# A change to a kernel

A Trainium2 kernel in raw Bass. Each change is traced through the code before it is run; then its result is given, and at the end why.

## The reference

~~~python
import numpy as np
import jax
import jax.numpy as jnp
def _softmax(x, axis=-1):
    return jax.nn.softmax(x, axis=axis)
def _gelu(x):
    return jax.nn.gelu(x, approximate=True)
def _silu(x):
    return jax.nn.silu(x)
def _sigmoid(x):
    return jax.nn.sigmoid(x)
def _layernorm(x, axis=-1, eps=1e-05):
    m = jnp.mean(x, axis=axis, keepdims=True)
    v = jnp.var(x, axis=axis, keepdims=True)
    return (x - m) / jnp.sqrt(v + eps)
def _scatter_add(tgt, idx, src, axis=0):
    return tgt.at[idx].add(src)
def _segment_sum(src, seg, n):
    return jax.ops.segment_sum(src, seg, n)
kernel_name = 'mk_adaln_d1_jaxref_r4_bd6188'
def setup_inputs(seed: int=0):
    np.random.seed(seed)
    _w = jnp.asarray
    def _L0_attn_setup():
        import jax, jax.numpy as jnp
        import numpy as np
        D_MODEL = 256
        N_HEADS = 16
        SEQ_LEN = 512
        BATCH = 4
        D_HEAD = D_MODEL // N_HEADS
        key = jax.random.key(seed)
        ks = jax.random.split(key, 5)
        s = 1.0 / np.sqrt(D_MODEL)
        x = jax.random.normal(ks[0], (BATCH, SEQ_LEN, D_MODEL), dtype=jnp.float32)
        W_qkv = jax.random.uniform(ks[1], (3 * D_MODEL, D_MODEL), jnp.float32, -s, s)
        b_qkv = jax.random.uniform(ks[2], (3 * D_MODEL,), jnp.float32, -s, s)
        W_o = jax.random.uniform(ks[3], (D_MODEL, D_MODEL), jnp.float32, -s, s)
        b_o = jax.random.uniform(ks[4], (D_MODEL,), jnp.float32, -s, s)
        return {'x': x, 'W_qkv': W_qkv, 'b_qkv': b_qkv, 'W_o': W_o, 'b_o': b_o}
    _L0_attn_in = _L0_attn_setup()
    def _L0_ffn_setup():
        import jax, jax.numpy as jnp
        import numpy as np
        D_MODEL, D_FF, N_EXPERTS, TOP_K = (256, 512, 8, 2)
        B, S = (2, 512)
        key = jax.random.key(seed)
        k1, k2, k3, k4 = jax.random.split(key, 4)
        scale = 0.02
        return {'x': jax.random.normal(k1, (B, S, D_MODEL), dtype=jnp.float32), 'gate_w': jax.random.normal(k2, (D_MODEL, N_EXPERTS), dtype=jnp.float32) * scale, 'w1': jax.random.normal(k3, (N_EXPERTS, D_MODEL, D_FF), dtype=jnp.float32) * scale, 'w2': jax.random.normal(k4, (N_EXPERTS, D_FF, D_MODEL), dtype=jnp.float32) * scale}
    _L0_ffn_in = _L0_ffn_setup()
    _L0_c = _w((lambda *s: np.random.randn(*s).astype(np.float32) * 0.05)(4, 256))
    _L0_wmod = _w((lambda *s: np.random.randn(*s).astype(np.float32) * 0.05)(256, 6 * 256) * 256 ** (-0.5))
    _d = {'L0_attn_x': _L0_attn_in['x'], 'L0_attn_W_qkv': _L0_attn_in['W_qkv'], 'L0_attn_b_qkv': _L0_attn_in['b_qkv'], 'L0_attn_W_o': _L0_attn_in['W_o'], 'L0_attn_b_o': _L0_attn_in['b_o'], 'L0_ffn_gate_w': _L0_ffn_in['gate_w'], 'L0_ffn_w1': _L0_ffn_in['w1'], 'L0_ffn_w2': _L0_ffn_in['w2'], 'L0_c': _L0_c, 'L0_wmod': _L0_wmod}
    _x0 = _d['L0_attn_x']
    _d['L0_attn_x'] = jax.random.normal(jax.random.fold_in(jax.random.key(seed), 1), (4, 1024, 256), dtype=_x0.dtype)
    del _x0
    return _d
def reference(L0_attn_x, L0_attn_W_qkv, L0_attn_b_qkv, L0_attn_W_o, L0_attn_b_o, L0_ffn_gate_w, L0_ffn_w1, L0_ffn_w2, L0_c, L0_wmod):
    def _L0_attn_ref(x, W_qkv, b_qkv, W_o, b_o):
        import jax, jax.numpy as jnp
        import numpy as np
        D_MODEL = 256
        N_HEADS = 16
        SEQ_LEN = 512
        BATCH = 4
        D_HEAD = D_MODEL // N_HEADS
        b, t, d = x.shape
        qkv = x @ W_qkv.T + b_qkv
        qkv = qkv.reshape(b, t, 3, N_HEADS, D_HEAD)
        Q, K, V = jnp.moveaxis(qkv, 2, 0)
        Q = Q.transpose(0, 2, 1, 3)
        K = K.transpose(0, 2, 1, 3)
        V = V.transpose(0, 2, 1, 3)
        scores = jnp.einsum('bhqd,bhkd->bhqk', Q, K) / np.sqrt(D_HEAD)
        causal = jnp.triu(jnp.full((t, t), -jnp.inf, dtype=scores.dtype), k=1)
        attn = jax.nn.softmax(scores + causal, axis=-1)
        O = jnp.einsum('bhqk,bhkd->bhqd', attn, V)
        O = O.transpose(0, 2, 1, 3).reshape(b, t, d)
        return O @ W_o.T + b_o
    def _L0_ffn_ref(x, gate_w, w1, w2):
        import jax, jax.numpy as jnp
        import numpy as np
        D_MODEL, D_FF, N_EXPERTS, TOP_K = (256, 512, 8, 2)
        B, S = (2, 512)
        router_logits = jnp.einsum('bsd,de->bse', x, gate_w)
        top_logits, top_idx = jax.lax.top_k(router_logits, TOP_K)
        top_w = jax.nn.softmax(top_logits, axis=-1)
        combine = jnp.sum(jax.nn.one_hot(top_idx, N_EXPERTS, dtype=x.dtype) * top_w[..., None], axis=-2)
        h = jax.nn.silu(jnp.einsum('bsd,edf->ebsf', x, w1))
        y = jnp.einsum('ebsf,efd->ebsd', h, w2)
        out = jnp.einsum('ebsd,bse->bsd', y, combine)
        return out
    x = L0_attn_x
    mod = (_silu(L0_c) @ L0_wmod).reshape(L0_c.shape[0], 6, 1, -1)
    sa, ca, ga, sb, cb, gb = (mod[:, 0], mod[:, 1], mod[:, 2], mod[:, 3], mod[:, 4], mod[:, 5])
    ga = (2 * (ga >= 0) - 1) * jnp.maximum(jnp.abs(ga), 0.25)
    gb = (2 * (gb >= 0) - 1) * jnp.maximum(jnp.abs(gb), 0.25)
    h = _layernorm(x, axis=-1) * (1 + ca) + sa
    x = x + ga * _L0_attn_ref(h, L0_attn_W_qkv, L0_attn_b_qkv, L0_attn_W_o, L0_attn_b_o)
    h = _layernorm(x, axis=-1) * (1 + cb) + sb
    x = x + gb * _L0_ffn_ref(h, L0_ffn_gate_w, L0_ffn_w1, L0_ffn_w2)
    return x
_drawn_inputs = setup_inputs
def setup_inputs(seed=0):
    import zlib
    import numpy as np
    out = dict(_drawn_inputs(seed))
    spreads = {}
    factors = {'L0_attn_W_qkv': 7.467,
     'L0_attn_b_qkv': 8.0,
     'L0_attn_W_o': 5.903,
     'L0_attn_b_o': 21.513,
     'L0_ffn_gate_w': 4.912,
     'L0_ffn_w1': 4.274,
     'L0_ffn_w2': 4.233,
     'L0_c': 3.062,
     'L0_wmod': 3.011}
    for name, (base, spread) in spreads.items():
        noise = np.random.default_rng([zlib.crc32(name.encode()), seed]).standard_normal(out[name].shape)
        drawn = base * np.exp(spread * noise) if base else spread * noise
        out[name] = jnp.asarray(drawn.astype(out[name].dtype))
    for name, factor in factors.items():
        out[name] = (out[name] * factor).astype(out[name].dtype)
    return out
~~~

## The kernel

This version passes the check below. Parts that the changes do not touch are left out, as marked.

~~~python
import struct
from contextlib import ExitStack
import concourse.bass as bass
from concourse import mybir
F32 = mybir.dt.float32
FR = mybir.dt.float32r
BF16 = mybir.dt.bfloat16
I32 = mybir.dt.int32
U32 = mybir.dt.uint32
ACT = mybir.ActivationFunctionType
ALU = mybir.AluOpType
AX = mybir.AxisListType
B, T, D, H = 4, 1024, 256, 16
NT = T // 128
E, FF = 8, 512
NG = 4 * B
NEG = -1.0e30
EPS = 1e-5
NW = 24
LAG = 3
TWO_MINUS_ONES = struct.unpack("<f", struct.pack("<I", 0xBF80BF80))[0]
WARM = 16
SLOTS = 5
SEGS = ((0, 3), (3, 4))
NF = (B * T * 2 + E * 127) // 128
NA = -(-((B - 1) * T * 2 - E * 127) // 128)
NL = (B - 1) * T * 2 // 128 + E
PAIRS = (6, 16)
RANGE = ((0, NL), (NA, NF))
EMPTY = 128 * (NF - NA)
def maxima_of(tiles):
    blocks = []
    for h in range(4):
        for q in tiles:
            blocks += [(h, q, 0, 4, False), (h, q, 4, q + 1, True)] if q >= 4 else [(h, q, 0, q + 1, True)]
    return blocks
MAXES_0 = maxima_of(range(4)) + maxima_of(range(4, 8))
MAXES_G = maxima_of(range(8))
NM0 = len(maxima_of(range(4)))
NM = len(MAXES_G)
LEAD = 34
CROW = 1.5
AHEAD = (17, 5)
MOD2_AT = -20
NEXT_QK = (-32, -36, -29, -22)
QK_AT = (9, 11, 18.5, 20.5)
SD1_AT, REP2_AT = -9, -5
SCORES = [(f, j, p) for f in range(2) for j in range(4 * f + 4) for p in range(2)]
def maxima(g):
    return MAXES_G if g else MAXES_0
def ahead(g, f):
    return 0 if g else AHEAD[f]
ROWS = [(which, n, part) for which, parts in enumerate(((0, 0, 0, 1, 1, 2), (0, 1, 2, 0, 1, 0)))
        for part in range(3) for n in range(6) if parts[n] == part]
def slot_of(g):
    return (g - (NG - 3)) % 3
def is_cut(n):
    f, j, _ = SCORES[n]
    return j >= 4 * f
def schedule():
    order, at, now = [], {}, [0]
    def run(parts):
        for n, (delay, step) in enumerate(parts):
            if delay and n:
                at.setdefault(now[0] + delay, []).insert(0, [(0, step)] + parts[n + 1:])
                return
            order.append(step)
    def place(w, k, parts):
        at.setdefault(NW * w + k, []).append(parts)
    def stats(b):
        return ([(min(n, 1), ("stat", b, n)) for n in range(NT)]
                + [(0.5, ("rstd", 1, b, n, 2)) for n in range(16)])
    def opening():
        def split(half):
            return [(kind, 0, which, half) for which in range(2) for kind in ("qk", "qk_hi", "qk_lo")]
        stat = [("stat", 0, n) for n in range(NT)]
        first, second = split(0), split(1)
        steps = stat[:4] + [("root", 0, 0), ("norm", 0, 0, 0), ("norm", 0, 0, 1), stat[4], ("mod",), ("clear",), ("tr", 0, 0, 0), ("trd",)]
        steps += stat[5:] + [first[0], ("root", 0, 1), *first[1:3], ("norm", 0, 1, 0), *first[3:], ("norm", 0, 1, 1)]
        steps += [("v", 0, 0), ("v", 0, 1), ("sd", 0, 0), ("rep", 0, 0)]
        steps += [("stat", 1, n) for n in range(NT)] + [("tr", 0, 0, 1), ("tr", 0, 1, 1)] + second
        steps += [("v", 0, 2), ("v", 0, 3), ("sd", 0, 1), ("rep", 0, 1)]
        return steps + [("root", 1, 2)]
    def ln2(b, wait=3, pace=1, rest=0.5, n4=4):
        parts, d = [(0, ("x2", b))], 0
        for n in range(NT):
            parts.append((d, ("stat2", b, n)))
            d = 1 if n % pace == pace - 1 else 0
        parts += [(d if n == 0 else rest if n % (n4 if pace > 1 else 1) == 0 else 0, ("rstd", 2, b, n, 2)) for n in range(16)]
        return parts + [(1 if tp else wait, ("h2", b, tp)) for tp in range(4)] + [(1, ("h2st", b))]
    def recip(u, wait=11):
        return [(0, ("lsum", u)), (wait, ("recip", u)), (1, ("lrec", u)), (1, ("lrep", u))]
    def logits(b, tp, rest=0.5):
        return [(0, ("lgt", b, tp)), (1, ("lg", b, tp)), (rest, ("top", b, tp, 0)), (rest, ("top", b, tp, 1))]
    def route(s, rest, many=1):
        return [(0 if n % many else rest, ("route", s, n)) for n in range(NR)]
    def table(s, at, rest, late):
        steps, places = seg_tiles(s) * 2 // PAIRS[s], []
        for c in range(steps):
            places.append((at + 4 * rest * c, [(rest if n else 0, ("hot", s, c, n)) for n in range(2)]))
            places.append((at + 4 * rest * c + 3 * rest + late, [(0, ("tok", s, c))]))
        places.append((at + 4 * rest * steps + late, [(rest, ("table", s, n)) for n in range(5)]))
        return places
    def combine(n):
        return [(0, ("comb", n)), (0.5, ("out_st", n))]
    def one(*step):
        return [(0, step)]
    nw = NW
# ... lines 109 to 111 left out
    for b in range(B):
        w = 4 * b - 3
        if b:
            for half in range(2):
                for k, step in zip((0, 1, 2.5, 3.5), (("norm", b, half, 0), ("norm", b, half, 1), ("tr", b, 0, half), ("tr", b, 1, half))):
                    place(w, 5 * half + k, [(0, step)])
            for tp in range(4):
                place(w + 1, 2 + 2 * tp, one("v", b, tp))
        if b > 1:
            place(w - 1, 4, stats(b))
        for tp in range(4):
            place((2, 3, 6, 10)[b], 4 + tp if b == 1 else 18 + 1.5 * tp, one("bias", b, tp))
    for u in range(2 * B):
        for n in range(4 if u else 0):
            which, half = n // 2, n % 2
            if u == 1:
                place(0, NEXT_QK[n] - 1, one("qka", u, which, half))
            place(*((0, NEXT_QK[n]) if u == 1 else (2 * u - 3, QK_AT[n])), [(0, ("qk", u, which, half)), (1, ("qk_hi", u, which, half)), (2, ("qk_lo", u, which, half))])
        if u:
            place(*((0, SD1_AT) if u == 1 else (2 * u - 3, 24)), one("sd", u, 2))
        if u < 2 * B - 1:
            place(2 * u + 2, 7, [(0, ("lsum", u)), (4, ("recip", u)), (1, ("lrec", u)), (2, ("lrep", u))])
            place(*((2 * u + 2, 17) if u < 6 else (NG - 1, 6.5)), one("div", u))
# ... lines 135 to 139 left out
        for tp, k in enumerate((20, 22, 23, 25)):
# ... lines 141 to 143 left out
        for tp in range(4):
            place(4 * b + 8, 9 + 2 * tp, logits(b, tp))
    place(NG - 3, 4, ln2(B - 2, 2, 2))
    for tp in range(4):
# ... lines 148 to 182 left out
        fill = []
# ... lines 184 to 186 left out
        score = (w, k) if 1 <= w < NG else None
# ... lines 188 to 211 left out
    def place(k, parts):
        at.setdefault(k, []).append(parts)
    place(0, recip(2 * B - 1, 1))
    place(4, one("div", 2 * B - 1))
    for tp in range(4):
        place(5 + tp, one("out", B - 1, tp))
    place(9, ln2(B - 1, 1, 4, 1, 6))
    for tp in range(4):
# ... lines 220 to 254 left out
def seg_tiles(s):
    return (SEGS[s][1] - SEGS[s][0]) * NT
ROUTE = ((5, 1, 3, 3, 2, 4, 2, 4, 4, 4, 5), (5, 1, 4, 4, 4, 5, 2, 4, 4, 5, 6))
NR = len(ROUTE[0])
RING = 10
def gat_ring(n):
    return n % RING if n < 3 * NT else RING + n - 3 * NT
SIGNALS = {
# ... lines 263 to 282 left out
    "max": {"m": 1, "mx": 1},
    "cmax": {"cp": 1},
    "crow": {"px": 1, "ct": 1, "cd": 16, "crow_a": lambda g, f: 16 * (f == 0), "crow": lambda g, f: 16 * (f > 0)},
    "score": {"st": 1, "exp": 1},
    "pv": {"pv": 1, "os": lambda g, f, j: int(j == 4 * f + 3)},
    "od": {"od0": lambda g: 80 * (g % 2 == 0), "od1": lambda g: 80 * (g % 2)},
    "lsum": {"lsum": 16},
# ... lines 290 to 323 left out
    "out_st": {f"o{i}": (lambda n, i=i: 16 * (gat_ring(n) == i)) for i in range(RING + NT)},
}
FIRST = {"c0": 16, "gbb": 16 * B, "wm0": 16, "wm1": 16, "ld_xa": 16, "ld_x0": 16, "ld_x1": 16, "ld_x2": 16, "ld_x3": 16, "ld_w": 16, "ld_bq": 16, "ld_o": 48, "ld_gw": 16,
         "ld_io": 32, "const": 13, "tok0": 1, "cu0": 7, "neg": 3, "neg_p": 4, "cs": 1, "po0": 1}
PX_READER = {"mod": ("mod", 1), "mod2": ("mod2", 1), "gates": ("gt", 1), "tr": ("hT", 1), "trd": ("mod", 1), "v": ("v", 1), "qk": ("sf", 1),
             "crow": ("ct", 1), "bvo": ("bvo", 1), "out": ("oa", 1), "lgt": ("h2t", 1), "lg": ("lg", 1), "route": ("route", 1), "tok": ("tok", 1)}
EARLY = {("tr", 0, 0, 0): 0, ("trd",): 1, ("qk", 0, 0, 0): 3, ("qk", 0, 1, 0): 4, ("tr", 0, 0, 1): 2, ("tr", 0, 1, 1): 5,
         ("qk", 0, 0, 1): 0, ("qk", 0, 1, 1): 1, ("v", 0, 0): 3, ("v", 0, 1): 4, ("v", 0, 2): 5, ("v", 0, 3): 2}
XN_LAST = {"tr": "px", "gates": "gd", "out": "om", "lg": "px"}
class Signal:
    def __init__(self, sem):
        self.sem, self.n, self.before, self.after = sem, 0, {}, {}
class Lane:
    def __init__(self, eng):
        self.eng, self.seen = eng, {}
    def wait_ge(self, sig, value):
        if value > self.seen.get(sig, 0):
            self.eng.wait_ge(sig.sem, value)
            self.seen[sig] = value
def adaln_block(nc, x, wqkvT, b_qk, b_v, woT, b_o, gate_w, w1, w2, cT, wmod, iota, out):
    ctx = ExitStack()
    def sb(name, shape, dt=F32, c=None):
        return (c or ctx).enter_context(nc.sbuf_tensor(name, shape, dt))
    def ps(name, shape, c=None):
        return (c or ctx).enter_context(nc.psum_tensor(name, shape, F32))
    with ctx:
        ident = sb("ident", [128, 128])
        identb = sb("identb", [128, 128], BF16)
        MT = sb("MT", [128, 128], BF16)
        XB = sb("XB", [128, NT, D])
        G3 = sb("G3", [128, B, 3, D])
        SBB, CBB, GA = [G3[:, :, i, :] for i in range(3)]
        MOD = sb("MOD", [128, 12, B])
        MS = sb("MS", [128, 4, B])
        LG = sb("LG", [128, B * NT, E])
        V8 = sb("V8", [128, B * NT, 8])
        I8 = sb("I8", [128, B * NT, 8], U32)
        IF = sb("IF", [128, B * NT, 2])
        TW = sb("TW", [128, 2, B * NT])
        OH = sb("OH", [128, 2, B * NT, E], BF16)
        OM = sb("OM", [128, B * NT, E], BF16)
        CC = sb("CC", [128, 25, E])
        TI = sb("TI", [128, E], I32)
        TF = sb("TF", [128, 4, E])
        CU = [sb(f"CU{i}", [128, 4 + E]) for i in range(6)]
        RM = sb("RM", [128, E])
        DI = sb("DI", [128, B * NT * 2], I32)
        DF = sb("DF", [128, 2, B * NT * 2])
        TK = sb("TK", [128, 2, NF])
        TM1 = sb("TM1", [128, 2, NF])
        DU = sb("DU", [128, NF - NA])
        TMI = sb("TMI", [128, NF], I32)
        TOK = sb("TOK", [128, NF], U32)
        ROW = sb("ROW", [128, NF], U32)
        TQ = sb("TQ", [1, 2, NF])
        TE = sb("TE", [1, NF], I32)
        IO = sb("IO", [128, 128])
        PI = sb("PI", [128, 1])
        EP = sb("EP", [128, 1])
        LOW = sb("LOW", [128, 128], BF16)
        ONE = sb("ONE", [128, 128], BF16)
        XN = sb("XN", [128, 4, D])
        H2 = XN[:, 0:2, :].rearrange("p a (k n) -> p (a k) n", k=2)
        BNS = sb("BNS", [128, 2, 6])
        MV = sb("MV", [128, B * NT, 2])
        RS = sb("RS", [128, B * NT])
        RT = sb("RT", [128, B * NT])
        VE = sb("VE", [128, B * NT])
        GW = sb("GW", [128, 2, E])
        att = ExitStack()
        XA = sb("XA", [128, (B - 1) * NT, D], F32, att)
        hT = sb("hT", [128, 2, T], F32, att)
        W = sb("W", [128, 2, 768], F32, att)
        SF = sb("SF", [128, 2, 512], F32, att)
        V = [sb("V0", [128, NT, H, 17], F32, att)]
        SP = sb("SP", [128, 3, 2, T], BF16, att)
        ZR = sb("ZR", [3, T], BF16, att)
        QK = sb("QK", [128, 3, 4, 2, T], BF16, att)
        PR = sb("PR", [128, SLOTS, 2, 512], F32, att)
        V.append(sb("V1", [128, NT, H, 17], F32, att))
        OS = sb("OS", [128, 2, T], F32, att)
        JK = sb("JK", [128, 2, 512], BF16, att)
        MK = sb("MK", [128, 512], BF16, att)
        MXA = sb("MXA", [128, 2, 4, 8], F32, att)
        MXF = sb("MXF", [128, 2, 4, 4], F32, att)
        CR = sb("CR", [128, 4, 8], F32, att)
        CP = sb("CP", [128, 3, 4, 8], BF16, att)
        CPH = sb("CPH", [128, 2, 3, 4, 4], BF16, att)
        CT = sb("CT", [96, 2, 128], BF16, att)
        BO = sb("BO", [128, D], F32, att)
        OP = sb("OP", [128, 2, T], F32, att)
        LP = sb("LP", [128, T], F32, att)
        LC = LP[:, 0:64]
        BVB = LP[:, 0:256].rearrange("p (c n) -> p c n", c=2)
        WO = sb("WO", [128, 2, D], F32, att)
        BQ = sb("BQ", [128, 4], F32, att)
        BV = sb("BV", [128, 2], F32, att)
        CS = sb("CS", [128, 2, B], F32, att)
        TM = sb("TM", [128, 2, D], F32, att)
        GBO = TM[:, 0, :]
# ... lines 424 to 428 left out
        HOTS = [[sb("OLO0", [128, 2, PAIRS[0], 128], BF16, hot), sb("OHI0", [128, 2, PAIRS[0], NL], BF16, hot),
# ... lines 430 to 436 left out
        XT = sb("XT", [128, 2, 2, 2, 128], FR, ffn)
        HS = sb("HS", [128, 2, FF], F32, ffn)
        HT = sb("HT", [128, 2, 2, 4, 128], FR, ffn)
        YO = sb("YO", [128, 4, D], F32, ffn)
        sb("PAD1", [128, D], F32, ffn)
        XL = sb("XL", [128, 3, D], F32, ffn)
        GB = sb("GB", [128, B, D], F32, ffn)
        end = ExitStack()
        YG = [sb(f"YG{i}", [128, 2, D], F32, end) for i in range(4)]
        XR = [sb(f"XR{i}", [128, D], F32, end) for i in range(4)]
# ... lines 447 to 454 left out
        last = ExitStack()
# ... lines 456 to 458 left out
        PX = ps("PX", [128, 512])
        pat = ExitStack()
        PS = [ps(f"PS{i}", [128, 512], pat) for i in range(3)]
        PM = [ps(f"PM{i}", [128, 512], pat) for i in range(3)]
        PO = ps("PO", [128, 512], pat)
        pat.close()
        pff = ExitStack()
        PHT = [ps(f"PHT{i}", [128, 4, 128], pff) for i in range(2)]
        PY = [ps("PY0", [128, 512], pff)]
        PXT = ps("PXT", [128, 4, 128], pff)
        PH = [ps(f"PH{i}", [128, 512], pff) for i in range(2)]
        PY.append(ps("PY1", [128, 512], pff))
        pff.close()
        CD = nc.dram_tensor("CD", [NG, 96, 128], BF16).ap()
        CDH = nc.dram_tensor("CDH", [2, 48, 128], BF16).ap()
        SD = nc.dram_tensor("SD", [2 * B, 3, 2, 128, T], BF16).ap()
        LD = nc.dram_tensor("LD", [2 * B, 8, T], F32).ap()
        GD = nc.dram_tensor("GD", [32, 128], F32).ap()
        X2 = nc.dram_tensor("X2", [B, T, D], F32).ap()
        H2D = nc.dram_tensor("H2D", [B * T, D], F32).ap()
        YT = nc.dram_tensor("YT", [EMPTY + B * T * 2, D], F32).ap()
        LR = nc.dram_tensor("LR", [2 * B, 8, T], F32).ap()
        order = schedule()
        names = dict.fromkeys(n for by in (FIRST, *SIGNALS.values()) for n in by)
        S = {n: Signal(ctx.enter_context(nc.semaphore(f"s_{n}"))) for n in names}
# ... lines 484 to 486 left out
        for step in order:
# ... lines 488 to 501 left out
        ring_s = {s: n for n, s in enumerate(s for s in order if s[0] == "score")}
# ... lines 503 to 506 left out
        def after(name, *step):
            return S[name], S[name].after[step]
        def read_done(lane, step):
            if step[:2] == ("qk", 0):
                lane.wait_ge(*after("sub_d", "qk_hi", *step[1:]))
            else:
                name, add = PX_READER[step[0]]
                lane.wait_ge(S[name], S[name].before[step] + add)
        def px_free(lane, step):
            if px_before[step] is not None:
                read_done(lane, px_before[step])
        def turned(lane, b, half):
            if (b, half) == (0, 0):
                lane.wait_ge(*after("hT", "tr", 0, 0, 0))
                lane.wait_ge(*after("mod", "trd"))
            else:
                lane.wait_ge(*after("hT", "tr", b, 1, half))
        def xn_free(lane, step):
            if xn_before[step] is not None:
                name = XN_LAST[xn_before[step][0]]
                lane.wait_ge(*after(name, *xn_before[step]))
        def bank(step):
            return (*PM, *PS, PX)[EARLY.get(step, 6)]
        def bank_free(lane, i):
            read_done(lane, px_seen[i])
        def raw(e):
            if 4 <= e < 6:
                return G3R[:, 4 * (e - 4):4 * (e - 3), :]
            return XN[:, :, :] if e == 6 else W2L[:, e].bitcast(F32)
        def sub_done(lane, key, stage):
            lane.wait_ge(*after("sub_d" if key[0] == 0 else "sub_p", stage, *key))
        def sd_done(lane, u, part, half=2):
            lane.wait_ge(*after(f"sd{part}", "sd", u, half if u else min(half, 1)))
            if u == 0 and part == 0:
                lane.wait_ge(*after("wm0", "sd", 0, 0))
        def xt(n0, n1):
            return XA[:, n0:n1, :] if n0 < (B - 1) * NT else XB[:, n0 - (B - 1) * NT:n1 - (B - 1) * NT, :]
        def x2_tiles(b):
            return X2[b].rearrange("(t p) d -> p t d", p=128)
        def store_wait(lane, tiles):
            for t in range(tiles - 4, tiles):
                lane.wait_ge(*after(f"ys{t % 4}", "ystore", t))
        def yo_done(lane, t):
            lane.wait_ge(*after("yo_d" if t < NL else "yo_a", "down", t))
        def od_wait(lane, g):
            lane.wait_ge(*after(f"od{g % 2}", "od", g))
        def sync_program(eng):
# ... lines 554 to 560 left out
            def copy_row(g, half, which, n, part):
                u, r, r0 = g // 2, slot_of(g), 64 * (g % 2)
                sl = slice(512 * (half == 1), T - 512 * (half == 0))
                eng.dma_start(QK[16 * n:16 * n + 16, r, :, which, sl],
                              SD[u, part, which, r0:r0 + 64, sl].rearrange("(h r) t -> r h t", r=16)
                              ).then_inc(S["rep_a" if half == 0 else f"rep{r}"].sem, 16)
            def store(u, half, part, which):
                for n in ((half,) if half < 2 else (0, 1)):
                    if part == 2:
                        sub_done(sp, (u, which, n), "qk_lo")
                    else:
                        sp.wait_ge(*after(("hi", "mid")[part], ("qk_hi", "qk_lo")[part], u, which, n))
                sl = slice(512 * (half == 1), T - 512 * (half == 0))
                name = "wm0" if (u, half, part, which) == (0, 0, 0, 0) else f"sd{part}"
                eng.dma_start(SD[u, part, which, :, sl], SP[:, part, which, sl]).then_inc(S[name].sem, 16)
            for step in order:
# ... lines 577 to 606 left out
                        eng.dma_start(IO[:, :], iota.partition_broadcast(128)).then_inc(S["ld_io"].sem, 16)
                        eng.dma_start(PI[:, :], iota.rearrange("(p o) -> p o", o=1)).then_inc(S["ld_io"].sem, 16)
# ... lines 609 to 666 left out
                elif kind == "h2st":
                    b = a[0]
                    for tp in range(4):
                        sp.wait_ge(*after("h2", "h2", b, tp))
                    eng.dma_start(H2D[b * T:(b + 1) * T, :].rearrange("(t p) d -> p t d", p=128),
                                  xt(b * NT, (b + 1) * NT)).then_inc(S[f"h2s{b}"].sem, 16)
                elif kind == "wload":
                    i, e = a
                    if i == 0:
# ... lines 676 to 678 left out
                        else:
                            sp.wait_ge(*after("px", "qk", 2 * B - 1, 1, 1))
                            sp.wait_ge(*after("px", "v", B - 1, 3))
                            sub_done(sp, (2 * B - 1, 1, 1), "qk_lo")
# ... lines 683 to 687 left out
                    else:
                        if e < 4:
                            sp.wait_ge(*after("st", "score", NG - 2, len(SCORES) - 1, 1))
                            sp.wait_ge(*after("px", "tok", 0, seg_tiles(0) * 2 // PAIRS[0] - 1))
                        elif e < 6:
# ... lines 693 to 698 left out
                elif kind == "gat":
                    n = a[0]
                    b, r = n // NT, gat_ring(n)
                    if n == 0:
                        sp.wait_ge(*after("om", "out", B - 1, 3))
                        sp.wait_ge(*after("px", "tok", 1, 0))
                        for i in range(B):
# ... lines 706 to 726 left out
        def gpsimd_program(eng):
            po = Lane(eng)
            const = S["const"].sem
            done = {n: 0 for n in ("const", "sub_p", "neg_p", "gbo", "div_p", "om", "bias", "h2", "both")}
            newest = []
            def turn(name):
                if newest:
                    po.wait_ge(S[newest[0]], done[newest[0]])
                done[name] += 1
                newest[:] = [name]
# ... lines 737 to 739 left out
            eng.affine_select(out=ident[:, :], in_=ident[:, :], compare_op=ALU.not_equal, fill=1.0, base=0,
                              pattern=[[-1, 128]], channel_multiplier=1).then_inc(const, 1)
            turn("const")
            eng.memset(MK[:, :], 0.0).then_inc(const, 1)
            turn("const")
            eng.affine_select(out=MK[:, 384:512], in_=MK[:, 384:512], compare_op=ALU.is_ge, fill=NEG, base=0,
                              pattern=[[-1, 128]], channel_multiplier=1).then_inc(const, 1)
            turn("const")
            eng.memset(identb[:, :], 0.0).then_inc(const, 1)
            turn("const")
            eng.affine_select(out=identb[:, :], in_=identb[:, :], compare_op=ALU.not_equal, fill=1.0, base=0,
                              pattern=[[-1, 128]], channel_multiplier=1).then_inc(const, 1)
            turn("const")
            eng.memset(MT[:, :], 0.0).then_inc(const, 1)
            turn("const")
            eng.affine_select(out=MT[:, :], in_=MT[:, :], compare_op=ALU.is_ge, fill=NEG, base=0,
                              pattern=[[1, 128]], channel_multiplier=-1).then_inc(const, 1)
            for v in V:
                turn("const")
                eng.memset(v[:, :, :, 16:17], 1.0).then_inc(const, 1)
# ... lines 760 to 764 left out
            eng.affine_select(out=LOW[:, :], in_=LOW[:, :], compare_op=ALU.is_ge, fill=0.0, base=-1,
                              pattern=[[1, 128]], channel_multiplier=-1).then_inc(const, 1)
            for step in order:
                kind, *a = step
                if kind == "qk_hi" and a[0] > 0:
                    u, which, half = a
                    q = SF[:, ring_sf[u, which, half] % 2, :]
                    po.wait_ge(*after("hi", *step))
                    turn("sub_p")
                    eng.tensor_tensor(q, q, SP[:, 0, which, half * 512:(half + 1) * 512], ALU.subtract).then_inc(S["sub_p"].sem, 1)
                elif kind == "qk_lo" and a[0] > 0:
                    u, which, half = a
                    sl = slice(half * 512, (half + 1) * 512)
                    po.wait_ge(*after("mid", *step))
                    turn("sub_p")
                    eng.tensor_tensor(SP[:, 2, which, sl], SF[:, ring_sf[u, which, half] % 2, :], SP[:, 1, which, sl],
                                      ALU.subtract).then_inc(S["sub_p"].sem, 1)
                elif kind == "clear":
                    for g in (1, 2):
                        for which, value in ((0, 0.0), (1, TWO_MINUS_ONES)):
                            turn("neg_p")
                            eng.memset(QK[96:128, slot_of(g), :, which, :].bitcast(F32), value).then_inc(S["neg_p"].sem, 1)
                elif kind == "div" and a[0] != 6:
                    u = a[0]
                    po.wait_ge(*after("lrep", "lrep", u))
                    if 2 * u + 3 < NG:
                        po.wait_ge(*after("cp", "cmax", 2 * u + 3, 2, 5))
                    turn("div_p")
                    eng.tensor_tensor(OP[:, u % 2, :], OP[:, u % 2, :], LP[:, :], ALU.mult).then_inc(S["div_p"].sem, 1)
                elif kind == "out":
                    b, tp = a
                    buf = (XN[:, 2:4, :], TM[:, :, :])[tp % 2]
                    po.wait_ge(*after("oa", *step))
                    turn("om")
                    eng.tensor_tensor(buf, buf, GA[:, b:b + 1, :].broadcast_to([128, 2, D]), ALU.mult).then_inc(S["om"].sem, 1)
                    xs = xt(b * NT + 2 * tp, b * NT + 2 * tp + 2)
                    po.wait_ge(S["om"], S["om"].before[step] + 1)
                    po.wait_ge(*after("bias", "bias", b, 3))
                    turn("om")
                    eng.tensor_tensor(xs, xs, buf, ALU.add).then_inc(S["om"].sem, 1)
                elif kind == "bias":
                    b, tp = a
                    xs = xt(b * NT + 2 * tp, b * NT + 2 * tp + 2)
                    if tp == 0:
                        po.wait_ge(*after("gb", "gates"))
                        po.wait_ge(*after("bvo", "boa"))
                        turn("gbo")
                        eng.tensor_tensor(GBO, GA[:, b, :], BO[:, :], ALU.mult).then_inc(S["gbo"].sem, 1)
                    po.wait_ge(*after("norm", "norm", b, 1, 1))
                    turn("bias")
                    eng.tensor_tensor(xs, xs, GBO.unsqueeze(1).broadcast_to([128, 2, D]), ALU.add).then_inc(S["bias"].sem, 1)
                elif kind == "h2" and a[0] < B - 1:
                    b, tp = a
                    xs = xt(b * NT + 2 * tp, b * NT + 2 * tp + 2)
                    po.wait_ge(*after("h2a", *step))
                    turn("h2")
                    eng.tensor_tensor(xs, xs, CBB[:, b:b + 1, :].broadcast_to([128, 2, D]), ALU.mult).then_inc(S["h2"].sem, 1)
                    po.wait_ge(S["h2"], S["h2"].before[step] + 1)
                    turn("h2")
                    eng.tensor_tensor(xs, xs, SBB[:, b:b + 1, :].broadcast_to([128, 2, D]), ALU.add).then_inc(S["h2"].sem, 1)
                elif kind == "hot" and a[2] == 1:
                    s, c, _ = a
                    t0, t1 = RANGE[s]
                    j0, np = PAIRS[s] * c + 2 * NT * SEGS[s][0], PAIRS[s]
                    _, high, both = [t[:, (c % 2) * (1 - s)] for t in HOTS[s]]
                    po.wait_ge(*after("hot", *step))
                    if c > 1:
                        po.wait_ge(*after("px", "tok", s, c - 2))
                    turn("both")
                    eng.tensor_tensor(both[:, :, 1, :], high, IO[:, j0 + 1:j0 + 1 + np].unsqueeze(2).broadcast_to([128, np, t1 - t0]),
                                      ALU.mult).then_inc(S["both"].sem, 1)
                elif kind == "xload":
                    t = a[0]
                    po.wait_ge(*after("table", "table", int(t >= NA), 4))
                    for b in range(B if t >= NA else B - 1):
                        po.wait_ge(S[f"h2s{b}"], 16)
                    if t >= 3:
                        po.wait_ge(*after("fx", "turnx", t - 3))
# ... lines 843 to 855 left out
            eng.dma_start(CS[:, :, :], cT.rearrange("(k p) b -> p k b", p=128)).then_inc(S["c0"].sem, 16)
# ... lines 857 to 860 left out
            eng.activation(CS[:, :, :], CS[:, :, :], ACT.Silu).then_inc(S["cs"].sem, 1)
# ... lines 862 to 872 left out
                    eng.activation(VE[:, sl], MV[:, sl, 1], ACT.Sqrt, bias=EP[:, 0:1]).then_inc(S["cs"].sem, 1)
# ... lines 874 to 882 left out
                                       scale=RS[:, n:n + 1]).then_inc(S["norm"].sem, 1)
# ... lines 884 to 910 left out
                                   bias=BQ[:, 2 * which:2 * which + 1]).then_inc(S["hi"].sem, 1)
# ... lines 912 to 916 left out
                                   ACT.Copy).then_inc(S["hi"].sem, 1)
# ... lines 918 to 925 left out
                    eng.activation(PR[:, slot, i, c0:512], PS[m % 3][:, c0:512], ACT.Exp, scale=0.25).then_inc(S["exp"].sem, 1)
# ... lines 927 to 1010 left out
            def passed(dv, s, which, c):
                tiles, first = (slice(0, NF), CU[1][0:1, 4:4 + E]) if s == 0 else (slice(NA, NF), TF[0:1, 3, :])
                for n, e in enumerate(which):
                    dv.wait_ge(S["route"], c + n)
                    eng.scalar_tensor_tensor(out=TQ[:, 1, tiles], in0=IO[0:1, tiles], scalar=first[:, e:e + 1], in1=TQ[:, 1, tiles],
                                             op0=ALU.is_ge, op1=ALU.add).then_inc(S["route"].sem, 1)
# ... lines 1017 to 1024 left out
                def wide(t):
                    return t.unsqueeze(1).broadcast_to([128, nt, E])
# ... lines 1027 to 1123 left out
            eng.memset(EP[:, :], EPS).then_inc(S["cu0"].sem, 1)
            eng.memset(QK[96:128, slot_of(0), :, 0, :].bitcast(F32), 0.0).then_inc(S["neg"].sem, 1)
            eng.memset(QK[96:128, slot_of(0), :, 1, :].bitcast(F32), TWO_MINUS_ONES).then_inc(S["neg"].sem, 1)
# ... lines 1127 to 1129 left out
                    eng.memset(PO[:, :], 0.0).then_inc(S["po0"].sem, 1)
                    eng.memset(ZR[:, :], 0.0).then_inc(S["neg"].sem, 1)
                    eng.memset(TK[:, :, :], 0.0).then_inc(S["tok0"].sem, 1)
                    for i in range(6):
                        eng.memset(CU[i][:, 0:4], 0.0).then_inc(S["cu0"].sem, 1)
# ... lines 1135 to 1176 left out
                                          ALU.add).then_inc(S["norm"].sem, 1)
# ... lines 1178 to 1214 left out
                    eng.scalar_tensor_tensor(out=SF[:, n % 2, :], in0=bank(("qk", *a))[:, :], scalar=BQ[:, 2 * which:2 * which + 1],
                                             in1=SP[:, 0, which, half * 512:(half + 1) * 512], op0=ALU.add,
                                             op1=ALU.subtract).then_inc(S["sub_d"].sem, 1)
# ... lines 1218 to 1307 left out
                    eng.tensor_tensor(xs, xs, CBB[:, b:b + 1, :].broadcast_to([128, 2, D]), ALU.mult).then_inc(S["h2"].sem, 1)
                    dv.wait_ge(S["h2"], S["h2"].before[step] + 1)
                    eng.tensor_tensor(xs, xs, SBB[:, b:b + 1, :].broadcast_to([128, 2, D]), ALU.add).then_inc(S["h2"].sem, 1)
# ... lines 1311 to 1433 left out
        def tensor_program(eng):
            pe = Lane(eng)
            expert = {}
            def expert_of(t):
                pe.wait_ge(*after("table", "table", int(t >= NA), 4))
                return eng.value_load(TE[0:1, t:t + 1], min_val=0, max_val=E - 1)
            def products(out_, stat, high, low, v, n):
                for j, (part, wt) in enumerate(((0, high), (0, low), (1, high))):
                    for c in range(n):
                        last = eng.matmul(out_, stat[:, part, c, :], wt[:, bass.ds(v, 1), c, :].rearrange("p a n -> p (a n)"),
                                          start=(j == 0 and c == 0), stop=(j == 2 and c == n - 1))
                return last
            def mod_columns(WM, cols, first=0):
                for i, col in enumerate(cols, first):
                    for k in range(2):
                        last = eng.matmul(PX[:, i * B:(i + 1) * B], WM[:, k, col:col + 128], CS[:, k, :], start=(k == 0),
                                          stop=(k == 1))
                return last
# ... lines 1452 to 1454 left out
            for step in order:
# ... lines 1456 to 1497 left out
                elif kind in ("qka", "qk"):
# ... lines 1499 to 1509 left out
                    eng.matmul(bank(step)[:, :], W[:, 1, col:col + 128], hT[:, 1, half * 512:(half + 1) * 512], start=False,
                               stop=True).then_inc(S["px"].sem, 1)
                elif kind == "warm":
                    pe.wait_ge(S["po0"], 1)
                    for n in range(2):
                        eng.matmul(PO[:, 0:384], identb[:, :], MK[:, 0:384], start=True, stop=True)
                elif kind == "max":
# ... lines 1517 to 1521 left out
                    else:
                        pe.wait_ge(*after(f"rep{r}", "rep", g, 2 if g else 1))
                    pe.wait_ge(S["neg"], 2)
                    if g > 0:
                        pe.wait_ge(S["neg_p"], 4)
                    if m >= 3:
                        pe.wait_ge(S["mx"], m - 2)
                    else:
                        bank_free(pe, m)
                    eng.matmul(PM[m % 3][:, 0:128 * (k1 - k0)], QK[:, r, h, 0, qt * 128:(qt + 1) * 128],
                               QK[:, r, h, 1, k0 * 128:k1 * 128], start=True, stop=True).then_inc(S["m"].sem, 1)
                elif kind == "crow":
                    g, f = a
                    n, cp = (96, CP) if f == 2 else (48, CPH[:, f])
                    px_free(pe, step)
                    pe.wait_ge(*after("cp", "cmax", g, f, 5))
                    eng.transpose(PX[:, :].bitcast(BF16)[0:n, 0:128], cp.rearrange("p s h q -> p (s h q)") if f < 2 else
                                  cp[:, :, :, :].rearrange("p s h q -> p (s h q)"), identb[:, :]).then_inc(S["px"].sem, 1)
                elif kind == "bvo":
                    pe.wait_ge(*after("bvo", "bvb"))
                    px_free(pe, step)
                    eng.matmul(PX[:, 0:D], BVB[:, 0, :], WO[:, 0, :], start=True, stop=False)
                    eng.matmul(PX[:, 0:D], BVB[:, 1, :], WO[:, 1, :], start=False, stop=True).then_inc(S["px"].sem, 1)
                elif kind == "score":
                    g, n, i = a
# ... lines 1547 to 1549 left out
                    if m >= 3:
                        pe.wait_ge(S["exp"], m - 2)
                    else:
                        bank_free(pe, 3 + m)
                    last = eng.matmul(PS[m % 3][:, c0:512], QK[:, r, h, 1, j * 128:(j + 1) * 128],
                                      QK[:, r, h, 0, 512 * f + c0:512 * f + 512], start=True, stop=True)
                    if is_cut(n):
                        pe.wait_ge(S["const"], 8)
                        last = eng.matmul(PS[m % 3][:, c0:c0 + 128], identb[:, :], MT[:, :], start=False, stop=True,
                                          skip_group_check=True)
                    last.then_inc(S["st"].sem, 1)
                elif kind == "pv":
                    g, f, j = a
                    c0 = 128 * max(0, j - 4 * f)
                    n = SCORES.index((f, j, 1))
                    m = ring_s["score", g, n, 1] // 2
                    pe.wait_ge(*after("exp", "score", g, n, 1))
                    pe.wait_ge(*after("v", "v", g // 4, j // 2))
                    if j == 0 and (g, f) != (0, 0):
                        pe.wait_ge(S["os"], S["os"].before[step])
                    elif j == 0:
                        pe.wait_ge(S["po0"], 1)
                        pe.wait_ge(S["const"], 10)
                    for i in range(4):
                        last = eng.matmul(PO[32 * i:32 * i + 17, c0:512], V[g // 4 % 2][:, j, 4 * (g % 4) + i, :],
                                          PR[:, (m - 1 + i // 2) % SLOTS, i % 2, c0:512], start=(j == 0), stop=(j == 4 * f + 3),
                                          skip_group_check=True)
                    last.then_inc(S["pv"].sem, 1)
                elif kind == "out":
                    b, tp = a
                    for u in (2 * b, 2 * b + 1):
                        pe.wait_ge(*after("div_d" if u == 6 else "div_p", "div", u))
                    px_free(pe, step)
                    for j in range(2):
# ... lines 1584 to 1588 left out
                elif kind == "lgt":
                    b, tp = a
                    n0 = b * NT + 2 * tp
                    pe.wait_ge(*after("h2", "h2", b, tp))
                    px_free(pe, step)
                    for i in range(4):
# ... lines 1595 to 1605 left out
                elif kind == "tok":
# ... lines 1607 to 1609 left out
                    pe.wait_ge(*after("hot", "hot", s, c, 1))
                    pe.wait_ge(*after("both", "hot", s, c, 1))
                    px_free(pe, step)
                    for j in range(PAIRS[s]):
# ... lines 1614 to 1616 left out
                elif kind == "route" and a[1] == 1:
                    s = a[0]
                    n0, nt = SEGS[s][0] * NT, seg_tiles(s)
                    om, end = OM[:, n0:n0 + nt, :].rearrange("p a n -> p (a n)"), (nt + 1) * E
                    pe.wait_ge(*after("route", "route", s, 0))
                    pe.wait_ge(S["const"], 13)
                    px_free(pe, step)
                    for i in range(nt):
                        eng.matmul(PX[:, nt * E:end], ONE[:, :], om[:, i * E:(i + 1) * E], start=(i == 0), stop=(i == nt - 1))
# ... lines 1626 to 1650 left out
                elif kind == "turnh":
# ... lines 1652 to 1655 left out
                    else:
                        pe.wait_ge(*after("exp", "score", NG - 1, len(SCORES) - 1, 1))
                    for c in range(4):
                        last = eng.transpose(PHT[t % 2][:, c, :], HS[:, t % 2, c * 128:(c + 1) * 128], ident[:, :])
# ... lines 1660 to 1671 left out
        def _(eng):
            sync_program(eng)
        @block.gpsimd
        def _(eng):
            gpsimd_program(eng)
        @block.scalar
        def _(eng):
            scalar_program(eng)
        @block.vector
        def _(eng):
            vector_program(eng)
        @block.tensor
        def _(eng):
            tensor_program(eng)
def kernel(**inputs):
# ... lines 1687 to 1706 left out
    for name, a in src.items():
        a = np.ascontiguousarray(a)
        arrays[f"in_{name}"] = a
        args.append(nc.dram_tensor(f"in_{name}", a.shape, mb.dt.from_np(a.dtype), kind="ExternalInput").ap())
    args.append(nc.dram_tensor("out_0", (4, 1024, 256), mb.dt.float32, kind="ExternalOutput").ap())
# ... lines 1712 to 1715 left out
~~~

## The check

Each version is built for the chip and then run in the instruction-level simulator with its race detector on. The run must end, and the outputs must be finite and agree with the reference within bounds. A version can fail by a data race, a semaphore race, a deadlock, NaN or inf, wrong values, a read of memory that it has not written, or a refusal by the build. The simulator fills memory that was never written with NaN and refuses most reads of bytes that still belong to an earlier tile.

## Change 1, to the kernel above

~~~diff
--- before.py
+++ after.py
@@ -43,7 +43,6 @@
 AHEAD = (17, 5)
 MOD2_AT = -20
 NEXT_QK = (-32, -36, -29, -22)
-QK_AT = (9, 11, 18.5, 20.5)
 SD1_AT, REP2_AT = -9, -5
 SCORES = [(f, j, p) for f in range(2) for j in range(4 * f + 4) for p in range(2)]
 def maxima(g):
@@ -126,9 +125,9 @@
             which, half = n // 2, n % 2
             if u == 1:
                 place(0, NEXT_QK[n] - 1, one("qka", u, which, half))
-            place(*((0, NEXT_QK[n]) if u == 1 else (2 * u - 3, QK_AT[n])), [(0, ("qk", u, which, half)), (1, ("qk_hi", u, which, half)), (2, ("qk_lo", u, which, half))])
+            place(*((0, NEXT_QK[n]) if u == 1 else (2 * u - 3, (9, 11)[u % 2] + 2 * n)), [(0, ("qk", u, which, half)), (1, ("qk_hi", u, which, half)), (2, ("qk_lo", u, which, half))])
         if u:
-            place(*((0, SD1_AT) if u == 1 else (2 * u - 3, 24)), one("sd", u, 2))
+            place(*((0, SD1_AT) if u == 1 else (2 * u - 3, 23)), one("sd", u, 2))
         if u < 2 * B - 1:
             place(2 * u + 2, 7, [(0, ("lsum", u)), (4, ("recip", u)), (1, ("lrec", u)), (2, ("lrep", u))])
             place(*((2 * u + 2, 17) if u < 6 else (NG - 1, 6.5)), one("div", u))
@@ -283,7 +282,7 @@
     "max": {"m": 1, "mx": 1},
     "cmax": {"cp": 1},
     "crow": {"px": 1, "ct": 1, "cd": 16, "crow_a": lambda g, f: 16 * (f == 0), "crow": lambda g, f: 16 * (f > 0)},
-    "score": {"st": 1, "exp": 1},
+    "score": {"st": 1, "exp": 1, "keep": lambda g, n, i: int(i == 1 and is_cut(n))},
     "pv": {"pv": 1, "os": lambda g, f, j: int(j == 4 * f + 3)},
     "od": {"od0": lambda g: 80 * (g % 2 == 0), "od1": lambda g: 80 * (g % 2)},
     "lsum": {"lsum": 16},
@@ -324,7 +323,7 @@
     "out_st": {f"o{i}": (lambda n, i=i: 16 * (gat_ring(n) == i)) for i in range(RING + NT)},
 }
 FIRST = {"c0": 16, "gbb": 16 * B, "wm0": 16, "wm1": 16, "ld_xa": 16, "ld_x0": 16, "ld_x1": 16, "ld_x2": 16, "ld_x3": 16, "ld_w": 16, "ld_bq": 16, "ld_o": 48, "ld_gw": 16,
-         "ld_io": 32, "const": 13, "tok0": 1, "cu0": 7, "neg": 3, "neg_p": 4, "cs": 1, "po0": 1}
+         "ld_io": 32, "const": 11, "tok0": 1, "cu0": 7, "neg": 3, "neg_p": 4, "cs": 1, "po0": 1}
 PX_READER = {"mod": ("mod", 1), "mod2": ("mod2", 1), "gates": ("gt", 1), "tr": ("hT", 1), "trd": ("mod", 1), "v": ("v", 1), "qk": ("sf", 1),
              "crow": ("ct", 1), "bvo": ("bvo", 1), "out": ("oa", 1), "lgt": ("h2t", 1), "lg": ("lg", 1), "route": ("route", 1), "tok": ("tok", 1)}
 EARLY = {("tr", 0, 0, 0): 0, ("trd",): 1, ("qk", 0, 0, 0): 3, ("qk", 0, 1, 0): 4, ("tr", 0, 0, 1): 2, ("tr", 0, 1, 1): 5,
@@ -349,7 +348,6 @@
     with ctx:
         ident = sb("ident", [128, 128])
         identb = sb("identb", [128, 128], BF16)
-        MT = sb("MT", [128, 128], BF16)
         XB = sb("XB", [128, NT, D])
         G3 = sb("G3", [128, B, 3, D])
         SBB, CBB, GA = [G3[:, :, i, :] for i in range(3)]
@@ -727,7 +725,7 @@
         def gpsimd_program(eng):
             po = Lane(eng)
             const = S["const"].sem
-            done = {n: 0 for n in ("const", "sub_p", "neg_p", "gbo", "div_p", "om", "bias", "h2", "both")}
+            done = {n: 0 for n in ("const", "sub_p", "neg_p", "gbo", "div_p", "om", "bias", "h2", "both", "keep")}
             newest = []
             def turn(name):
                 if newest:
@@ -749,11 +747,6 @@
             turn("const")
             eng.affine_select(out=identb[:, :], in_=identb[:, :], compare_op=ALU.not_equal, fill=1.0, base=0,
                               pattern=[[-1, 128]], channel_multiplier=1).then_inc(const, 1)
-            turn("const")
-            eng.memset(MT[:, :], 0.0).then_inc(const, 1)
-            turn("const")
-            eng.affine_select(out=MT[:, :], in_=MT[:, :], compare_op=ALU.is_ge, fill=NEG, base=0,
-                              pattern=[[1, 128]], channel_multiplier=-1).then_inc(const, 1)
             for v in V:
                 turn("const")
                 eng.memset(v[:, :, :, 16:17], 1.0).then_inc(const, 1)
@@ -779,6 +772,15 @@
                     turn("sub_p")
                     eng.tensor_tensor(SP[:, 2, which, sl], SF[:, ring_sf[u, which, half] % 2, :], SP[:, 1, which, sl],
                                       ALU.subtract).then_inc(S["sub_p"].sem, 1)
+                elif kind == "score" and a[2] == 1 and is_cut(a[1]):
+                    g, n, _ = a
+                    f, j, _ = SCORES[n]
+                    c0 = 128 * (j - 4 * f)
+                    pr = PR[:, ring_s[step] // 2 % SLOTS, :, c0:c0 + 128]
+                    po.wait_ge(*after("exp", *step))
+                    turn("keep")
+                    eng.affine_select(out=pr, in_=pr, compare_op=ALU.is_ge, fill=0.0, base=0, pattern=[[0, 2], [1, 128]],
+                                      channel_multiplier=-1).then_inc(S["keep"].sem, 1)
                 elif kind == "clear":
                     for g in (1, 2):
                         for which, value in ((0, 0.0), (1, TWO_MINUS_ONES)):
@@ -1553,10 +1555,6 @@
                         bank_free(pe, 3 + m)
                     last = eng.matmul(PS[m % 3][:, c0:512], QK[:, r, h, 1, j * 128:(j + 1) * 128],
                                       QK[:, r, h, 0, 512 * f + c0:512 * f + 512], start=True, stop=True)
-                    if is_cut(n):
-                        pe.wait_ge(S["const"], 8)
-                        last = eng.matmul(PS[m % 3][:, c0:c0 + 128], identb[:, :], MT[:, :], start=False, stop=True,
-                                          skip_group_check=True)
                     last.then_inc(S["st"].sem, 1)
                 elif kind == "pv":
                     g, f, j = a
@@ -1565,11 +1563,13 @@
                     m = ring_s["score", g, n, 1] // 2
                     pe.wait_ge(*after("exp", "score", g, n, 1))
                     pe.wait_ge(*after("v", "v", g // 4, j // 2))
+                    if is_cut(n):
+                        pe.wait_ge(*after("keep", "score", g, n, 1))
                     if j == 0 and (g, f) != (0, 0):
                         pe.wait_ge(S["os"], S["os"].before[step])
                     elif j == 0:
                         pe.wait_ge(S["po0"], 1)
-                        pe.wait_ge(S["const"], 10)
+                        pe.wait_ge(S["const"], 8)
                     for i in range(4):
                         last = eng.matmul(PO[32 * i:32 * i + 17, c0:512], V[g // 4 % 2][:, j, 4 * (g % 4) + i, :],
                                           PR[:, (m - 1 + i // 2) % SLOTS, i % 2, c0:512], start=(j == 0), stop=(j == 4 * f + 3),
@@ -1619,7 +1619,7 @@
                     n0, nt = SEGS[s][0] * NT, seg_tiles(s)
                     om, end = OM[:, n0:n0 + nt, :].rearrange("p a n -> p (a n)"), (nt + 1) * E
                     pe.wait_ge(*after("route", "route", s, 0))
-                    pe.wait_ge(S["const"], 13)
+                    pe.wait_ge(S["const"], 11)
                     px_free(pe, step)
                     for i in range(nt):
                         eng.matmul(PX[:, nt * E:end], ONE[:, :], om[:, i * E:(i + 1) * E], start=(i == 0), stop=(i == nt - 1))
~~~

### Trace

1. Hunks in order.
 - `QK_AT` goes. `qk` steps for u≥2 sit at `(9, 11)[u % 2] + 2 * n`, and `sd` moves from 24 to 23. This touches SF, SP and SD.
 - `SIGNALS["score"]` gains `keep`.
 - `FIRST["const"]` goes from 13 to 11.
 - Tile MT (256 B per partition) and its memset and select go.
 - `done` gains `keep`.
 - GpSimd gains an `affine_select` over PR.
 - PE loses the mask matmul into PS and the wait `const` 8.
 - `pv` gains a wait on `keep`, and its `const` 10 becomes 8.
 - `route`: `const` 13 becomes 11.

2. Timing. For even u the qk starts are 9, 11, 13, 15; for odd u they are 11, 13, 15, 17. The last chain is hi at +1 and lo at +3, so 18 or 20, before `sd` at 23. Inputs for u=2b: the last `tr` of b is at 5+3.5=8.5 in window 4b-3, before 9. For u=2b+1 the window is 4b-1, and the next `tr` into hT comes in window 4b+1. Middle trip u=4: window 5, starts 9 to 15, after tr(2,1,1) at 8.5. Last trip u=7: window 11, lo at 20, sd at 23. PX and SF ownership is computed from `order` (`px_before`, `ring_sf`), so the waits move with it. Some SP reuse waits are in left-out lines. No printed line still uses `QK_AT`; left-out uses cannot be seen.

3. Const count. ident takes 2 increments, MK 3 and 4, identb 5 and 6. MT was 7 and 8; the V ones were 9 and 10 and become 7 and 8. The remaining ones end at 13, now 11. `pv` wants V0 and V1 ones: `const` 8 is right. `route` wants ONE: 11 is the new total. Waits at or below 6 keep their meaning. The removed wait at 8 also covered identb on PE. `crow` reads identb with no printed const wait, and the max branch and the start of the PE program are partly left out. Every `turn("const")` serialises the chain, so no intermediate value is ambiguous.

4. Is `keep` a legal operation? PR is SBUF F32, so GpSimd may touch it; PS in PSUM is not touched. `pr = PR[:, slot, :, c0:c0 + 128]` has shape [128, 2, 128], matching `pattern=[[0, 2], [1, 128]]`. The value is q - p. It keeps q≥k and fills 0.0 elsewhere, the same triangle MT had with NEG. Partition is k because `QK[..., 1, j*128...]` is stationary; free is q. The two heads share the triangle through step 0.

5. Which slots? A score step is (g, n, i) with i the head in the pair, and n has p in (0, 1). For j=0, f=0, g=0: n=0 gives ring 0 and 1, slot 0; n=1 gives ring 2 and 3, slot 1. `pv` has m=1 and reads slots (0, 0, 1, 1) with i%2 as (0, 1, 0, 1). `keep` fires for n=0 and n=1 at i=1 and clears both planes of slots 0 and 1. Middle case f=1, j=4, c0=0: `is_cut` is true (4≥4), columns 0:128. For j=7: c0=384, columns 384:512, inside the written range c0:512. For f=1, j<4, `is_cut` is false: no select, and `pv` adds no wait. The last trip is SCORES index 23 (f=1, j=7, p=1).

6. Ordering of the new access. Writer: ScalarE exp for i=0 and i=1, with `po.wait_ge(*after("exp", *step))` at the count of i=1. ScalarE is strict FIFO by the Trainium skill's PSUM page, and the exp count reaches the i=1 value only after both have incremented. Reader: `pv` waits `after("keep", "score", g, n, 1)` with p=1; the p=0 select is earlier. The Trainium skill's GPSIMD page warns that consecutive Pool instructions are no barrier between cores; `turn("keep")` waits for the previous Pool instruction's increment, so the count implies both landed.

7. Counts of `keep`: 16 per g (8 cut j values times 2), one increment per instruction, agreeing with `int(i == 1 and is_cut(n))`. `S` gets the name from `SIGNALS`. `done["keep"]` starts at 0 and rises once per select. No FIRST entry is needed.

8. Slot reuse: with 5 slots, the exp for pair m+5 must follow the `pv` that read pair m. That wait is in left-out lines, but the `pv` count it would use now implies `keep`. Between exp and `pv` no other reader of PR is printed.

9. Could Pool block? `div` waits on `cmax(2u+3, 2, 5)` and on `lrep`. If that cmax lay later in `order` than a `pv` whose `keep` stands behind `div`, PE would never reach the max. `div` is at k=17 of window 2u+2 and its maxima belong to the next group with LEAD 34; the placement lines are left out. The final `crow` has to pass through two DMAs before the next window starts, which argues for an early cmax, but the printed lines do not prove it. This stays an open risk.

10. PS bank: with the mask matmul gone, the single start/stop matmul still covers c0:512, and `then_inc` sits on it.

11. Does exp overflow before the select? The row shift is the causal maximum (the max blocks on the diagonal are marked True and MK carries NEG), while entries with k>q are now unmasked. q and k components have std about 0.269·16=4.3, so a raw score has std about 74. Row 0 of a batch has only key 0 in its maximum. An excess above about 355 overflows exp(0.25·s), which is some 4.8 sigma; with 127 other keys and 64 batch-head pairs such a case is possible. So inf can stand in PR.

12. Does that inf travel? The select replaces by fill rather than multiplying, and every such entry has q<k within the cut block, so it becomes 0.0 before `pv`. Row sums come from the ones column of V through the same matmul, so they see zeros too. The stated requirement is on outputs. Only a stop on an inf on the way would fail this; the Trainium skill does not say whether one exists.

13. Pool load: 16 selects per group delay `pv`, which is time rather than correctness. V rows and SP subtractions keep their own waits.

14. Weighing. Counts, slots, triangle and orders hold. The remaining risks rank as a transient inf in PR being reported (E), then Pool order behind `div` (D). The riskiest new access is the in-place select on PR, closed by `pe.wait_ge(*after("keep", "score", g, n, 1))` together with the exp wait. The forecast is a pass.

Verdict before the run: it passes the check (chance of passing: 66 in 100).

### Result

The version produced NaN or inf.

~~~text
NonfiniteError: dt.float32@PS0_set:[[512, 128], [1, 512]]_acted has 133 nonfinite elements, 0.20294189453125%
~~~

## Trying a fix

Steps 11 and 12: the 133 nonfinite elements belong to the `_acted` result of an exp over a full-width `PS0` tile. The inf is refused before `keep` can clear it. The repair can bound cut scores between `st` and `Exp`; ScalarE can do that in place.

~~~diff
--- before.py
+++ after.py
@@ -283,5 +283,5 @@
     "cmax": {"cp": 1},
     "crow": {"px": 1, "ct": 1, "cd": 16, "crow_a": lambda g, f: 16 * (f == 0), "crow": lambda g, f: 16 * (f > 0)},
-    "score": {"st": 1, "exp": 1, "keep": lambda g, n, i: int(i == 1 and is_cut(n))},
+    "score": {"st": 1, "exp": 1, "low": lambda g, n, i: int(is_cut(n)), "keep": lambda g, n, i: int(i == 1 and is_cut(n))},
     "pv": {"pv": 1, "os": lambda g, f, j: int(j == 4 * f + 3)},
     "od": {"od0": lambda g: 80 * (g % 2 == 0), "od1": lambda g: 80 * (g % 2)},
@@ -926,5 +926,10 @@
                     if m // 2 >= SLOTS:
                         ac.wait_ge(S["pv"], (m // 2 - SLOTS) // 2 + 1)
-                    eng.activation(PR[:, slot, i, c0:512], PS[m % 3][:, c0:512], ACT.Exp, scale=0.25).then_inc(S["exp"].sem, 1)
+                    cut = is_cut(a[1])
+                    if cut:
+                        eng.activation(PS[m % 3][:, c0:512], PS[m % 3][:, c0:512], ACT.Relu, scale=-1.0).then_inc(S["low"].sem, 1)
+                        eng.wait_ge(S["low"].sem, after("low", "score", *a)[1])
+                    eng.activation(PR[:, slot, i, c0:512], PS[m % 3][:, c0:512], ACT.Exp,
+                                   scale=-0.25 if cut else 0.25).then_inc(S["exp"].sem, 1)
                 elif kind == "pv":
                     g, f, j = a
~~~

`Relu` with scale -1 stores -min(s, 0), so `Exp` with scale -0.25 yields at most 1. Causal scores, already shifted by their row maximum, change only by rounding. The wait on `low` orders the in-place PSUM write before its read, and PE still reuses the bank after `exp`. Risks: one more semaphore, `a` bound by a left-out line, and Pool order behind `div`, which the first fault may have hidden. A pass is likelier than not. Chance of passing: 77 in 100.

The patched version passed the check.

The run bears out the cause: with cut scores capped at 0, exp stays finite, and the select still supplies the zeros. It cures the fault and keeps the removal of `MT` and its matmul; nothing was run on a chip. It costs one more ScalarE pass and a wait per cut score, over `c0:512`. A VectorE minimum on `c0:c0 + 128` of PS, with its own signal, might serve instead; it was not run. The binding of `a` was a guess at a left-out line; the build accepted it.

## Why change 1 failed

The rule comes from the message: an activation's own result is tested, so a later fill with zero comes too late. Before the change, the mask matmul added NEG to keys later than the query ahead of `st`, so exp gave 0 there.

On a chip (not run) the code points to no harm: every masked entry lies in the selected block and `pv` waits for `keep`.

The trace in hindsight. Step 12 let the overflow go: "The stated requirement is on outputs." That was taken from the check's sentence on outputs, although its list of failures names "NaN or inf" without limiting it to outputs. With step 11 already calling an overflow possible, step 14 should have ranked a stop on inf above a pass.

Step 11 also understated the size. It took the spread of one score, about 74. In row 0 the shift is itself one random score, so the excess is a difference with spread near 74·√2, about 105. Then 355 is about 3.4 sigma, not 4.8, which makes overflow more likely. Neither figure by itself accounts for so many elements in one tile.

Step 9 left a possible Pool order problem behind `div` open. The patched version keeps the wait of `pv` on `keep`, and its run ended, so that order does not deadlock there.

To carry over. When a mask moves from before an exponential to after it, while the row shift is still the maximum over the keys that the mask keeps, make sure that the masked exponents stay below about 88.7, where exp overflows fp32; bound them if nothing else does. This simulator checks the activation's result even if a later instruction overwrites it.
